# A change to a kernel

A Trainium2 kernel in raw Bass. Each change is traced through the code before it is run; then its result is given, and at the end why.

## The inputs

From the reference program:

~~~python
kernel_name = 'mk_xattn_ffn_d1_seqx_r4_0a30d2'
~~~

The reference program's inputs, by name, type and shape:

~~~text
x: float32 [128, 128, 256]
ctx_1024: float32 [128, 128, 256]
L0_xattn_wq: float32 [256, 256]
L0_xattn_wk: float32 [256, 256]
L0_xattn_wv: float32 [256, 256]
L0_xattn_wo: float32 [256, 256]
L0_ffn_W_in: float32 [256, 1024]
L0_ffn_b_in: float32 [1024]
L0_ffn_W_out: float32 [1024, 256]
L0_ffn_b_out: float32 [256]
~~~

## The kernel

This version passes the check below. Parts that the changes do not touch are left out, as marked.

~~~python
from contextlib import ExitStack
import concourse.bass as bass
from concourse import mybir
ALU = mybir.AluOpType
ACT = mybir.ActivationFunctionType
F32 = mybir.dt.float32
F16 = mybir.dt.float16
BF16 = mybir.dt.bfloat16
I16 = mybir.dt.int16
I32 = mybir.dt.int32
U32 = mybir.dt.uint32
AX_X = mybir.AxisListType.X
AX_XY = mybir.AxisListType.XY
P = 128
# ... lines 15 to 17 left out
KTOP = 4
UNROLL = 10
INT16 = 32767.0
INT8 = 127.0
TINY = 1e-8
EPS = 1e-5
SAVED = 6
PARTS_OF_F = ((0, 3), (3, 6), (6, 8))
# ... lines 26 to 32 stand in the diff
C_ID = C_DFT + P
# ... lines 34 to 41 stand in the diff
CORR_UP = W_UP * W_UP * Q_DOWN * G_UP
def by_head(a, axis):
    s = a.shape
    return a.reshape(s[:axis] + (HD, NH) + s[axis + 1:]).swapaxes(axis, axis + 1).reshape(s)
def constants():
    import numpy as np
    t = np.arange(P)
    f = np.arange(NF)
    table = np.zeros((P, C_ALL), np.float64)
    time = t % HD * NH + t // HD
    angle = 2 * np.pi * np.outer(t, f) / P
    table[:, C_DFT:C_DFT + NF] = np.cos(angle)
    table[:, C_DFT + NF:C_DFT + P] = -np.sin(angle)
    alternating = np.cos(np.pi * t)
    table[:, C_DFT] = 1 + alternating
    table[:, C_DFT + NF] = 1 - alternating
# ... lines 58 to 62 left out
    for n, m in enumerate((cos, -sin)):
        for b in range(2):
            inverse[b * NF:(b + 1) * NF, n, :] = m * G_UP
    inv16 = np.zeros((P, 2, 2, P), np.float16)
    inv16[:, 0] = inverse
    inv16[:, 1] = inverse - inv16[:, 0]
    table[:, C_DFT:C_DFT + P] = table[time, C_DFT:C_DFT + P]
    table[:, C_ID:C_ID + P] = np.eye(P)
# ... lines 71 to 79 stand in the diff
    FF = w_in.shape[0]
    DC = D // P
    FC = FF // P
    PAIRS = B // 2
    QUADS = B // 4
    assert L == P and DC == 2 and QUADS % 2 == 0
    x_v = x.rearrange("(n b) l d -> n l b d", b=2)
    out_q = out
    with ExitStack() as ctx:
        def sb(name, shape, dt):
            return ctx.enter_context(nc.sbuf_tensor(name, shape, dt))
        def sem(name):
            return ctx.enter_context(nc.semaphore(name))
        cst = sb("cst", [P, C_ALL], F32)
        dft = cst[:, C_DFT:C_DFT + P]
        ident = cst[:, C_ID:C_ID + P]
        mask = cst[:, C_MASK:C_MASK + 2]
        turn = cst[:, C_TURN:C_TURN + 1]
        inv16 = sb("inv16", [P, 2, 2, P], F16)
        win16 = sb("win16", [P, FC, DC, P], F16)
        wout16 = sb("wout16", [P, FC, D], F16)
        store_x = sb("store_x", [P, (QUADS + 2) * 1024], F32)
        w16 = store_x[:, 0:2048].bitcast(F16).rearrange("p (s w c n) -> p s w c n", s=2, w=4, c=DC)
# ... lines 103 to 117 stand in the diff
        hmax = sb("hmax", [P, QUADS, FC // 2], F32)
        win_max = sb("win_max", [P, FC], F32)
        win_up = sb("win_up", [P, FC], F32)
        wout_max = sb("wout_max", [P, FC], F32)
        wout_up = sb("wout_up", [P, FC], F32)
# ... lines 123 to 129 stand in the diff
        arena = sb("arena", [P, ARENA], F32)
        at = [0]
        def cut(n, words, shape):
            a = at[0]
            at[0] += n * words
            assert at[0] <= ARENA
            return [arena[:, a + k * words:a + (k + 1) * words].rearrange(shape[0], **shape[1]) for k in range(n)]
        PAIR = ("p (b d) -> p b d", dict(b=2))
# ... lines 138 to 170 left out
        raw = store_x[:, (QUADS + 2) * 1024 - 10240:(QUADS + 2) * 1024]
        w_in_raw = raw[:, 0:2048].rearrange("p (c d) -> p c d", c=FC)
        w_out_raw = raw[:, 2048:4096].rearrange("p (c n) -> p c n", c=FC)
# ... lines 174 to 176 left out
        minus_mean = raw[:, 7168:7168 + P]
# ... lines 178 to 188 left out
        bank = [ctx.enter_context(nc.psum_tensor(f"bank{n}", [P, 512], F32)) for n in range(8)]
        hot = bank[2][:, 0:2 * P].rearrange("p (g r k) -> p g r k", g=4, r=HD)
        small = lambda a, n: bank[2][:, 2 * P + a:2 * P + a + n].rearrange("p (g k) -> p g k", g=4)
        head_dim_i = small(0, 16).bitcast(I32)
        rsum = small(16, 4)
        rsum_of = small(20, 8)
        four = lambda n: bank[n][:, :].rearrange("p (c b l) -> p c b l", c=2, b=2)
        corr = lambda g: bank[5 + g % 2][:, g // 2 * P:(g // 2 + 1) * P]
        pair = lambda n: bank[n][:, :].rearrange("p (b d) -> p b d", b=2)
        names = """const_in direct_in w_in_loaded w_out_in b_in_in b_out_in w_in_scaled ln1_stats
            ln2_stats v_done q_done vt_out q_out terms_done sums_done inv_done sc_top hd_done
            top_done shift_done exp_done mt_out ot_done ot_out ot_low sum_high cs_ready ct_high
# ... lines 201 to 213 stand in the diff
        s_x1_st = [sem(f"s_x1_st{n}") for n in range(2)]
        s_x1_ld = [sem(f"s_x1_ld{n}") for n in range(2)]
        s_h_st = [sem(f"s_h_st{n}") for n in range(2)]
        s_h_ld = [sem(f"s_h_ld{n}") for n in range(4)]
        s_xt = [sem(f"s_xt{n}") for n in range(3)]
        s_out = [sem(f"s_out{n}") for n in range(2)]
        def wait(eng, s, n):
# ... lines 221 to 233 left out
        def _(sp):
            def rows(v, p):
                if isinstance(p, int):
                    return v[p]
                names = "abcde"[:len(v.shape) - 1]
                return v[(bass.ds(p, 1),) + (slice(None),) * (len(v.shape) - 1)].rearrange(
                    f"n {' '.join(names)} -> (n {names[0]}) {' '.join(names[1:])}")
            def load_x(p):
                wait(sp, S["x1_done"], p - (UNROLL - 1))
                sp.dma_start(xin[p % UNROLL], x_v[p]).then_inc(s_x_in[p % UNROLL], 16)
            def load_turned(p):
                wait(sp, S["ct_ready"], p)
                sp.dma_start(cturn, ctx_turned[p]).then_inc(s_t_in, 16)
            def load_x_turned(p):
                wait(sp, S["xt_ready"], p)
                sp.dma_start(xturn, x_turned[p]).then_inc(s_xt_in, 16)
            def store_x1(p):
                wait(sp, S["x1_done"], p + 1)
# ... lines 252 to 259 stand in the diff
                    store_x1(t - 7)
                if active(t, 0) and t > 0:
                    load_turned(t)
                if active(t, 0) and t > 0:
# ... lines 264 to 277 stand in the diff
                step(t)
            store_x1(PAIRS - 8)
            load_turned(PAIRS - 1)
            load_x(PAIRS - 1)
            store_x1(PAIRS - 7)
            load_x_turned(PAIRS - 1)
            store_x1(PAIRS - 6)
# ... lines 285 to 289 left out
            for m in range(2):
                sp.wait_ge(s_x1_st[m], 16 * (PAIRS // 2))
            def store_hidden(q, m):
                sp.wait_ge(S["b_gelu"], q * FC + (FC + SAVED))
                sp.dma_start(h_dram[q], halls[m].rearrange("p f t -> p (f t)")).then_inc(s_h_st[m], 16)
            def load_hidden(q, m, part):
                n = m * 2 + part
                if isinstance(q, int) and q < 2 and part == 0:
                    sp.wait_ge(s_h_st[m], 16)
                wait(sp, S["c_hq"], (q - 2) * 3 + (part + 1))
                sp.dma_start(hidden_in[n], rows(h_dram, q)[:, part * 1536:(part + 1) * 1536]).then_inc(s_h_ld[n], 16)
            def load_x1(q, m):
                wait(sp, s_out[m], 16 * ((q - m) // 2) if isinstance(q, int) else (q - m) * 8)
                sp.dma_start(yq[m], rows(x1_dram, q)).then_inc(s_x1_ld[m], 16)
            def store(q, m):
                wait(sp, S["c_out"], (q + 1) * 2)
                sp.dma_start(rows(out_q, q), yq[m]).then_inc(s_out[m], 16)
            def turn_x(q):
                sp.wait_ge(S["xlo_done"], q + 1)
                wait(sp, S["b_mm"], (q - 2) * FC)
                sp.dma_start_transpose(xt[q % 3].rearrange("p s n c t -> p (s n c) t"), xq[:, q].rearrange("p s k -> p (s k)")).then_inc(s_xt[q % 3], 16)
            sp.wait_ge(s_win, 16)
            for q in range(QUADS - 2):
                turn_x(q + 2)
                store_hidden(q, q % 2)
            for m, part in ((0, 0), (0, 1), (1, 0)):
                load_hidden(m, m, part)
            store_hidden(QUADS - 2, 0)
            store_hidden(QUADS - 1, 1)
            sp.wait_ge(S["b_gelu"], (QUADS + 1) * FC)
            load_hidden(1, 1, 1)
# ... lines 321 to 326 stand in the diff
                for part in range(2):
                    load_hidden(q, m, part)
            load_quad(2, 0)
            load_quad(3, 1)
            store(0, 0)
            with sp.Fori(1, QUADS // 2 - 1) as i:
                for m in range(2):
# ... lines 334 to 336 left out
            load_x1(QUADS - 2, 0)
            store(QUADS - 3, 1)
            load_x1(QUADS - 1, 1)
            store(QUADS - 2, 0)
            store(QUADS - 1, 1)
            for m in range(2):
                sp.wait_ge(s_out[m], 16 * (QUADS // 2))
        @block.tensor
        def _(pe):
            def spread_over_partitions(k, values):
                return nc.tensor.transpose(bank[5][:, k * P:(k + 1) * P], values.broadcast_to([P, P]), ident)
            PARTS = ((0, 0), (1, 0), (0, 1))
            def mean_of_wq():
                pe.wait_ge(S["center"], 1)
                pe.wait_ge(s_w_in[0], 16)
# ... lines 352 to 357 stand in the diff
                pe.wait_ge(S["ct_ready"], p + 1)
                wait(pe, S["qf_out"], upto(p) if taken is None else taken)
                for b in range(2):
                    for c in range(DC):
                        for k, (i, j) in enumerate(PARTS):
                            last = nc.tensor.matmul(bank[1][:, b * D:(b + 1) * D], ct16[:, i, c, b * P:(b + 1) * P], w16[:, j, 3, c, :],
                                                    start=c == 0 and k == 0, stop=c == DC - 1 and k == 2)
                last.then_inc(S["kp_done"], 1)
            def project_q(p, taken=None):
# ... lines 367 to 369 left out
                wait(pe, S["kf_out"], upto(p + 1) if taken is None else taken)
                for b in range(2):
                    for c in range(DC):
                        for k, (i, j) in enumerate(PARTS):
                            last = nc.tensor.matmul(bank[1][:, b * D:(b + 1) * D], xt16[:, i, c, b * P:(b + 1) * P], w16[:, j, 0, c, :],
                                                    start=c == 0 and k == 0, stop=c == DC - 1 and k == 2)
                last.then_inc(S["qp_done"], 1)
            def dft_k(p):
                if p == 0:
                    pe.wait_ge(S["const_in"], 16)
                pe.wait_ge(S["kf_out"], p + 1)
                wait(pe, S["terms_done"], p)
                for r in range(2):
                    for b in range(2):
                        last = nc.tensor.matmul(bank[3][b * NF:(b + 1) * NF, r * D:(r + 1) * D], dft[:, r * NF:(r + 1) * NF], kf[:, b, :],
                                                start=True, stop=True)
                last.then_inc(S["k_done"], 1)
            def dft_q(p):
# ... lines 388 to 391 left out
                for r in range(2):
                    for b in range(2):
                        last = nc.tensor.matmul(bank[4][b * NF:(b + 1) * NF, r * D:(r + 1) * D], dft[:, r * NF:(r + 1) * NF], qf[:, b, :],
                                                start=True, stop=True)
                last.then_inc(S["q_done"], 1)
            def project_v(p, taken=None):
# ... lines 398 to 401 left out
                wait(pe, S["ot_out"], upto(p - 3) if taken is None else taken)
                for e in range(DC):
                    for c in range(DC):
                        for k, (i, j) in enumerate(PARTS):
                            last = nc.tensor.matmul(bank[7][:, e * D:(e + 1) * D], w16[:, j, 1, c, e * P:(e + 1) * P],
                                                    ct16[:, i, c, :], start=c == 0 and k == 0, stop=c == DC - 1 and k == 2)
                last.then_inc(S["v_done"], 1)
            def attend(p, taken=None):
# ... lines 410 to 412 left out
                wait(pe, S["vt_out"], upto(p + 4) if taken is None else taken)
# ... lines 414 to 417 left out
            def project_out(p):
# ... lines 419 to 421 left out
                wait(pe, S["x1_done"], p)
# ... lines 423 to 428 left out
            def inverse(p):
# ... lines 430 to 433 left out
                for e in range(DC):
                    for k in range(2):
                        for l, (i, j) in enumerate(PARTS):
                            for b in range(2):
                                half_of = slice(b * NF, (b + 1) * NF)
                                last = nc.tensor.matmul(bank[5 + b][:, e * P:(e + 1) * P], cs16[half_of, i, k, e * P:(e + 1) * P],
                                                        inv16[half_of, j, k, :], start=k == 0 and l == 0, stop=k == 1 and l == 2)
                last.then_inc(S["inv_done"], 1)
            def turn_early(n):
                pe.wait_ge(S["xn1_done"], n + 1)
                pe.wait_ge(S[("qf_out", "terms_done", "q_out", "top_done")[n]], PAIRS)
                if n == 0:
                    pe.wait_ge(S["kf_out"], PAIRS)
                for b in range(2):
# ... lines 448 to 453 stand in the diff
                    project_v(t)
# ... lines 455 to 462 stand in the diff
                if active(t, 0):
                    dft_k(t)
                    dft_q(t)
                if active(t, 1):
                    inverse(t - 1)
            for t in range(PAIRS - 2):
                step(t)
# ... lines 470 to 490 left out
            turn_early(0)
            turn_early(1)
            attend(PAIRS - 1, PAIRS)
            project_out(PAIRS - 2)
            turn_early(2)
            turn_early(3)
            project_out(PAIRS - 1)
# ... lines 498 to 506 stand in the diff
                        pe.wait_ge(S[("xhi_done", "xlo_done")[s]], q + 1)
                    for c in range(DC):
                        last = nc.tensor.matmul(bank[f][:, :].rearrange("p (n t) -> p n t", n=4), win16[:, f, c, :], xt[q % 3][:, s, :, c, :],
                                                start=s == 0 and c == 0, stop=s == 1 and c == DC - 1)
                return last
            pe.wait_ge(S["x_scale"], 1)
            pe.wait_ge(s_win, 16)
            for q in range(QUADS):
                if q > 1:
                    pe.wait_ge(s_xt[q % 3], 16 * ((q - 2) // 3 + 1))
                for f in range(FC):
# ... lines 518 to 525 stand in the diff
                    if f in HIGH_ON_ACT[m]:
                        wait(pe, S["c_hi_act"], act_high(pairs, m, f))
                    else:
                        wait(pe, S["c_hi_dve"], dve_high(pairs, m, f))
                    for s in range(2):
                        if s == 1:
                            wait(pe, S["c_lo"], q * FC + (f + 1))
# ... lines 533 to 544 stand in the diff
            with pe.Fori(1, QUADS // 2) as i:
                output(i * 2, 0, i)
                output(i * 2 + 1, 1, i)
        @block.scalar
# ... lines 549 to 555 stand in the diff
                    act.wait_ge(S["w_centred"], 1)
                else:
                    act.wait_ge(s_w_in[n], 16)
                nc.scalar.activation(w16[:, 0, n], w_attn_raw[:, n], ACT.Copy, scale=W_UP).then_inc(S["w_high"], 1)
            def exponent(p):
                act.wait_ge(S["shift_done"], p + 1)
                wait(act, S["mul_done"], p - 1)
                wait(act, S["ssum_done"], p - 1)
                nc.scalar.activation(ex[p % 2], shift, ACT.Exp, scale=1.0 / CORR_UP).then_inc(S["exp_done"], 1)
            def take_k(p):
                act.wait_ge(S["kp_done"], p + 1)
                wait(act, S["k_done"], p)
                copy(kf.rearrange("p b e -> p (b e)"), bank[1][:, :], "kf_out")
# ... lines 569 to 579 left out
            def take_v(p):
# ... lines 581 to 583 left out
                nc.scalar.activation(xnt[:, p].rearrange("p b d -> p (b d)"), bank[7][:, :], ACT.Copy, scale=1.0 / W_UP).then_inc(S["vt_out"], 1)
            def high_ct(p):
                act.wait_ge(s_t_in, p * 16 + 16)
                wait(act, S["v_done"], p)
                wait(act, S["kp_done"], p)
# ... lines 589 to 593 left out
            def take_q(p):
                act.wait_ge(S["q_done"], p + 1)
                wait(act, S["terms_done"], p)
                nc.scalar.activation(qs[:, 0:2, :].rearrange("p r e -> p (r e)"), bank[4][:, :], ACT.Copy, scale=Q_DOWN)
                nc.scalar.activation(qs[:, 2, :], bank[4][:, 0:D], ACT.Copy, scale=turn).then_inc(S["q_out"], 1)
# ... lines 599 to 612 left out
            def high_ot(p):
                act.wait_ge(S["ot_done"], p + 1)
                wait(act, S["y_done"], p - 1)
                copy(ot16[p % 2][:, 0].rearrange("p c b l -> p (c b l)"), bank[7][:, :], "ot_high")
            def take_ot(p):
                act.wait_ge(S["ot_high"], p + 1)
                wait(act, S["ot_low"], p - 1)
                copy(ot32[p % 2].rearrange("p c b l -> p (c b l)"), bank[7][:, :], "ot_out")
            def take_early(n):
                act.wait_ge(S["turned_early"], n + 1)
                if n == 0:
                    act.wait_ge(S["k_done"], PAIRS)
# ... lines 625 to 627 left out
                copy(early[:, n // 2, n % 2 * 2:n % 2 * 2 + 2], bank[EARLY_BANK[n]][:, :].rearrange("p (b c l) -> p b c l", b=2, c=DC), "early_out")
            def scaled_w_in(f):
                if f == 0:
                    act.wait_ge(S["w_in_scaled"], 1)
                nc.scalar.activation(w_in_i[:, f, :], w_in_raw[:, f, :], ACT.Copy, scale=win_up[:, f:f + 1]).then_inc(S["w_in_i"], 1)
            def stage_w_in(k):
                act.wait_ge(S["w_in_i"], 2 * k + 2)
                copy(w_in_q[:, 2 * k:2 * k + 2, :], w_in_i[:, 2 * k:2 * k + 2, :], "w_in_staged")
            def scaled_w_out(f):
                if f == 0:
                    act.wait_ge(S["w_out_scaled"], 1)
                nc.scalar.activation(w_out_i[:, f, :], w_out_raw[:, f, :], ACT.Copy, scale=wout_up[:, f:f + 1]).then_inc(S["w_out_i"], 1)
            def stage_w_out(k):
# ... lines 641 to 655 stand in the diff
                    spread_blocks(t - 4)
                if active(t, 1):
                    take_k(t - 1)
                    take_v(t - 1)
                if active(t, 6):
# ... lines 661 to 666 stand in the diff
                    exponent(t - 3)
                if active(t, 1):
                    take_q_scaled(t - 1)
                if active(t, 4):
                    high_ot(t - 4)
                if active(t, 0):
                    high_xt(t)
                if active(t, 4):
                    take_ot(t - 4)
# ... lines 676 to 682 stand in the diff
                weights(t)
            for t in range(PAIRS - 1):
                step(t)
            take_k(PAIRS - 2)
            normalize2(PAIRS - 7)
            exponent(PAIRS - 4)
            high_ct(PAIRS - 1)
# ... lines 690 to 726 left out
            def gelu(dst, b, f, done):
                nc.scalar.activation(dst, bank[b][:, :], ACT.Gelu, bias=b_in_sb[:, f:f + 1],
# ... lines 729 to 744 left out
            with act.Fori(1, QUADS // 2) as i:
# ... lines 746 to 748 left out
            def to_int(q, m, part):
                a, b = PARTS_OF_F[part]
                wait(act, S["c_lo"], (q - 1) * FC + b)
# ... lines 752 to 758 left out
            def high(q, f):
                if isinstance(q, int) and q == 0 and f in (1, 6):
                    act.wait_ge(s_h_st[f // 6], 16 * (QUADS // 2))
                act.wait_ge(S["c_hq"], q * 3 + (sum(f >= b for _, b in PARTS_OF_F) + 1))
                wait(act, S["c_f"], (q - 1) * FC + (f + 1))
# ... lines 764 to 779 left out
            with act.Fori(1, QUADS // 2 - 1) as i:
                quad(i * 2, 0)
                quad(i * 2 + 1, 1)
            quad(QUADS - 2, 0)
            quad(QUADS - 1, 1, False)
        @block.gpsimd
        def _(pool):
# ... lines 787 to 790 left out
            def scale_both(p):
# ... lines 792 to 802 left out
                if ln2:
                    nc.gpsimd.tensor_scalar(nm[m], mv[m][:, 0, :, 0:1], -1.0, None, ALU.mult)
                nc.gpsimd.tensor_scalar(rs[m][:, a:b], mv[m][:, a:b, :, 1:2], EPS, None, ALU.add).then_inc(S["ln_pow"], 1)
# ... lines 806 to 808 left out
                if ln2:
# ... lines 810 to 812 left out
                    last = nc.gpsimd.tensor_tensor(nm[m], nm[m], rs[m][:, 0], ALU.mult)
                last.then_inc(S["scales_done"], 1)
            def add_terms(p):
                pool.wait_ge(S["terms_done"], p + 1)
                wait(pool, S["cs_ready"], p)
                nc.gpsimd.tensor_tensor(csum, prod[:, :, 0, :], prod[:, :, 1, :], ALU.add).then_inc(S["sums_done"], 1)
            def low_cs(p):
                pool.wait_ge(S["sum_high"], p + 1)
                nc.gpsimd.tensor_tensor(cs16[:, 1], csum, cs16[:, 0], ALU.subtract).then_inc(S["cs_ready"], 1)
            def low_ot(p):
                pool.wait_ge(S["ot_out"], p + 1)
                nc.gpsimd.tensor_tensor(ot16[p % 2][:, 1], ot32[p % 2], ot16[p % 2][:, 0], ALU.subtract).then_inc(S["ot_low"], 1)
            def low_ct(p):
                pool.wait_ge(S["ct_high"], p + 1)
                nc.gpsimd.tensor_tensor(ct16[:, 1], cturn, ct16[:, 0], ALU.subtract).then_inc(S["ct_ready"], 1)
            def low_xt(p):
                pool.wait_ge(S["xt_high"], p + 1)
                nc.gpsimd.tensor_tensor(xt16[:, 1], xturn, xt16[:, 0], ALU.subtract).then_inc(S["xt_ready"], 1)
            def take_shift(p):
# ... lines 832 to 837 stand in the diff
                if active(t, 3):
                    low_cs(t - 3)
                if active(t, 1):
                    low_xt(t - 1)
                if active(t, 5):
                    low_ot(t - 5)
                scale_both(t - 6)
                if active(t, 2):
# ... lines 846 to 851 stand in the diff
            low_cs(PAIRS - 4)
            low_xt(PAIRS - 2)
            scale_both(PAIRS - 7)
            take_shift(PAIRS - 4)
            low_ot(PAIRS - 6)
            add_terms(PAIRS - 3)
            low_ct(PAIRS - 1)
# ... lines 859 to 868 left out
            low_ot(PAIRS - 4)
            scale_both(PAIRS - 5)
            take_shift(PAIRS - 1)
            low_ot(PAIRS - 3)
            scale_both(PAIRS - 4)
            low_ot(PAIRS - 2)
            scale_both(PAIRS - 3)
# ... lines 876 to 908 stand in the diff
            chain = [0]
            def link(ins):
                chain[0] += 1
                ins.then_inc(S["w_scale_chain"], 1)
                dve.wait_ge(S["w_scale_chain"], chain[0])
            def largest_w(raw, top_, k):
                V.tensor_reduce(top_[:, 2 * k:2 * k + 2], raw[:, 2 * k:2 * k + 2, :], AX_X, ALU.max, apply_absolute_value=True).then_inc(S["w_scale_chain"], 1)
                chain[0] += 1
            def scales(top_, up):
                dve.wait_ge(S["w_scale_chain"], chain[0])
                link(V.tensor_scalar(top_[:, :], top_[:, :], TINY, None, ALU.max))
                link(V.reciprocal(up[:, :], top_[:, :]))
                return V.tensor_scalar(up[:, :], up[:, :], INT8, None, ALU.mult)
            def center_wq():
                dve.wait_ge(S["w_mean"], 1)
                V.tensor_tensor(w_attn_raw[:, 0], w_attn_raw[:, 0], bank[4][:, 0:D].unsqueeze(1).broadcast_to([P, DC, D]), ALU.add).then_inc(S["w_centred"], 1)
            def low_w(n, k):
                flat = lambda v: v.rearrange("p c n -> p (c n)")
                dve.wait_ge(S["w_high"], k + 1)
                if n == 0:
# ... lines 929 to 946 stand in the diff
                dve.wait_ge(s_x_in[p % UNROLL], 16 * (p // UNROLL + 1))
                wait(dve, S["ln1_stats"], p)
                for b in range(2):
                    last = V.bn_stats(st1[:, b, :], xin[p % UNROLL][:, b, :])
                last.then_inc(S["ln_chain"], 1)
            def moments1(p):
                dve.wait_ge(S["ln_chain"], p + 1)
# ... lines 954 to 957 left out
            def one_hot(p):
                dve.wait_ge(S["hd_done"], p + 1)
                V.tensor_tensor(hot, cst[:, C_HD:C_HD + HD].unsqueeze(1).unsqueeze(3).broadcast_to([P, 4, HD, KTOP]),
                                head_dim_i.unsqueeze(2).broadcast_to([P, 4, HD, KTOP]), ALU.is_equal).then_inc(S["hot_done"], 1)
            def sum_ex(p):
                dve.wait_ge(S["exp_done"], p + 1)
                V.tensor_reduce(ssum, ex[p % 2], AX_X, ALU.add).then_inc(S["ssum_done"], 1)
            def weigh_hot(p):
                dve.wait_ge(S["exp_done"], p + 1)
                dve.wait_ge(S["hot_done"], p + 1)
                V.tensor_tensor(hot, hot, ex[p % 2].unsqueeze(2).broadcast_to([P, 4, HD, KTOP]), ALU.mult).then_inc(S["mul_done"], 1)
            def invert_sum(p):
                dve.wait_ge(S["ssum_done"], p + 1)
                wait(dve, S["rsum_done"], p)
                V.reciprocal(rsum, ssum).then_inc(S["rsum_chain"], 1)
            def mask_sum(p):
                dve.wait_ge(S["rsum_chain"], p + 1)
                wait(dve, S["w2_done"], p)
                V.tensor_tensor(rsum_of, rsum.broadcast_to([P, 4, 2]), mask.unsqueeze(1).broadcast_to([P, 4, 2]), ALU.mult).then_inc(S["rsum_done"], 1)
            def sum_hot(p):
                dve.wait_ge(S["mul_done"], p + 1)
                wait(dve, S["w2_done"], p)
                V.tensor_reduce(wmix, hot, AX_X, ALU.add).then_inc(S["wsum_done"], 1)
            def spread_weights(p):
# ... lines 982 to 984 left out
                V.tensor_tensor(wmask, wmix.unsqueeze(2).broadcast_to([P, 4, 2, HD]), rsum_of.unsqueeze(3).broadcast_to([P, 4, 2, HD]),
                                ALU.mult).then_inc(S["w2_done"], 1)
            def turn_weights(p):
                dve.wait_ge(S["w2_done"], p + 1)
                wait(dve, S["mt_out"], p)
                V.transpose(blocks.rearrange("p g k -> p (g k)"), wmask.rearrange("p g j r -> p (g j r)")).then_inc(S["bt_done"], 1)
            def products(p):
                dve.wait_ge(S["k_done"], p + 1)
                dve.wait_ge(S["q_out"], p + 1)
                wait(dve, S["cs_ready"], p)
                ps = bank[3][:, :].rearrange("p (r e) -> p r e", r=2)
                V.tensor_tensor(prod[:, 0, :, :], qs[:, 0:2, :], ps, ALU.mult)
                V.tensor_tensor(prod[:, 1, :, :], qs[:, 1:3, :], ps, ALU.mult).then_inc(S["terms_done"], 1)
            def residual(p):
                dve.wait_ge(S["y_done"], p + 1)
                wait(dve, s_x1_st[p % 2], p // 2 * 16)
                wait(dve, S["xn1_done"], p - 1)
                V.scalar_tensor_tensor(x1[p % 2], pair(0), 1.0 / W_UP, xin[p % UNROLL], ALU.mult, ALU.add).then_inc(S["x1_done"], 1)
            def statistics2(p):
                dve.wait_ge(S["x1_done"], p + 1)
# ... lines 1005 to 1031 left out
            V.memset(minus_mean, -1.0 / D).then_inc(S["center"], 1)
# ... lines 1033 to 1159 left out
            def then(ins):
                sc[0] += 1
                ins.then_inc(S["sc_chain"], 1)
                dve.wait_ge(S["sc_chain"], sc[0])
            dve.wait_ge(S["xmax_part"], PAIRS)
            V.tensor_reduce(xm_part, xmax[:, :], AX_X, ALU.max).then_inc(S["xm_ready"], 1)
            for m in range(2):
                dve.wait_ge(s_x1_st[m], 16 * (PAIRS // 2))
            dve.wait_ge(S["xmax_all"], 1)
            then(V.tensor_reduce(one[:, 0:2], bank[5][:, 0:2 * P].rearrange("p (k j) -> p k j", k=2), AX_X, ALU.max))
            then(V.tensor_scalar(x_amax, x_amax, TINY, None, ALU.max))
            then(V.reciprocal(x_up, x_amax))
            V.tensor_scalar(x_up, x_up, INT16, None, ALU.mult).then_inc(S["x_scale"], 1)
            dve.wait_ge(S["x_scale"], 1)
            def round_x(q):
# ... lines 1175 to 1182 left out
                V.tensor_scalar(xi, src, x_up, None, ALU.mult).then_inc(S["xi_done"], 1)
# ... lines 1184 to 1186 left out
                V.tensor_tensor(low, xi, high, ALU.subtract).then_inc(S["xlo_done"], 1)
            round_x(0)
            then(V.tensor_scalar(z_scale[:, :], win_max[:, :], x_amax, 1.0 / INT8, ALU.mult, ALU.mult))
            V.tensor_scalar(z_scale[:, :], z_scale[:, :], 1.0 / INT16, None, ALU.mult).then_inc(S["x_scale"], 1)
            then(V.reciprocal(wo_topr, wo_top))
            then(V.tensor_scalar(wout_rel[:, :], wout_max[:, :], wo_topr, None, ALU.mult))
# ... lines 1193 to 1202 left out
            for q in range(QUADS):
                if q + 2 < QUADS:
                    round_x(q + 2)
                largest(q, q % 2)
            dve.wait_ge(S["b_max"], QUADS * FC // 2)
            V.tensor_reduce(hm_part, hmax[:, :, :], AX_XY, ALU.max).then_inc(S["hmax_part"], 1)
            dve.wait_ge(S["hmax_all"], 1)
            then(V.tensor_reduce(h_amax, bank[5][:, 0:P], AX_X, ALU.max))
            then(V.tensor_scalar(h_amax, h_amax, TINY, None, ALU.max))
            then(V.reciprocal(h_up, h_amax))
# ... lines 1213 to 1219 stand in the diff
                        dve.wait_ge(s_h_st[0], 16 * (QUADS // 2))
                    dve.wait_ge(S["c_hq"], q * 3 + (sum(f >= b for _, b in PARTS_OF_F) + 1))
                    wait(dve, S["c_f"], (q - 1) * FC + (f + 1))
                    V.tensor_scalar(gbuf[:, 0, f, :], hq[:, f, :], wout_rel[:, f:f + 1], None, ALU.mult).then_inc(S["c_hi_dve"], 1)
                def rest(f):
                    if f in HIGH_ON_ACT[m]:
                        wait(dve, S["c_hi_act"], act_high(pairs, m, f))
                    else:
                        wait(dve, S["c_hi_dve"], dve_high(pairs, m, f))
                    V.scalar_tensor_tensor(gbuf[:, 1, f, :], hq[:, f, :], wout_rel[:, f:f + 1], gbuf[:, 0, f, :],
                                           ALU.mult, ALU.subtract).then_inc(S["c_lo"], 1)
# ... lines 1231 to 1237 left out
            def finish(q, m, j):
                if j == 0:
                    wait(dve, s_x1_ld[m], 16 * ((q - m) // 2 + 1) if isinstance(q, int) else (q - m) * 8 + 16)
                    dve.wait_ge(S["c_f"], (q + 1) * FC)
                V.scalar_tensor_tensor(yq[m][:, j * 512:(j + 1) * 512], bank[m * 2 + j][:, :], y_scale, yq[m][:, j * 512:(j + 1) * 512],
                                       ALU.mult, ALU.add).then_inc(S["c_out"], 1)
            round_h(0, 0, 0, False)
            round_h(1, 1, 0)
            with dve.Fori(1, QUADS // 2) as i:
                round_h(i * 2, 0, i)
                round_h(i * 2 + 1, 1, i)
            for j in range(2):
                finish(QUADS - 1, 1, j)
_INS = ["x", "x_turned", "ctx_turned", "L0_xattn_wq", "L0_xattn_wk", "L0_xattn_wv", "L0_xattn_wo",
        "L0_ffn_W_in", "L0_ffn_b_in", "L0_ffn_W_out", "L0_ffn_b_out"]
def kernel(**inputs):
# ... lines 1254 to 1259 left out
    def turned(name):
        c = _np.asarray(inputs[name])
        return by_head(c, 1).reshape(c.shape[0] // 2, 2, P, 2, P).transpose(0, 4, 3, 1, 2).reshape(-1, P, 2, 2 * P)
    inputs = dict(inputs, x_turned=turned("x"), ctx_turned=turned("ctx_1024"))
    for name in _INS:
# ... lines 1265 to 1269 left out
        if name.endswith("wo"):
            a = by_head(a.reshape(2, P, 2 * P), 1).reshape(a.shape)
        if name[-2:] in ("wq", "wk", "wv"):
            a = a.reshape(2 * P, NH, 2, HD).transpose(0, 2, 1, 3).reshape(a.shape)
        a = _np.ascontiguousarray(a)
        arrays[f"in_{name}"] = a
        args.append(nc.dram_tensor(f"in_{name}", a.shape, _mybir.dt.from_np(a.dtype), kind="ExternalInput").ap())
    for name, table in zip(("table", "inverse_table"), constants()):
        arrays[name] = table
        args.append(nc.dram_tensor(name, table.shape, _mybir.dt.from_np(table.dtype), kind="ExternalInput").ap())
    shape = inputs["x"].shape
    args.append(nc.dram_tensor("out_0", (shape[0] // 4, P, 4 * shape[2]), _mybir.dt.float32, kind="ExternalOutput").ap())
    args.append(nc.dram_tensor("x1_scratch", (shape[0] // 4, P, 4 * shape[2]), _mybir.dt.float32, kind="Internal").ap())
    args.append(nc.dram_tensor("hidden_scratch", (shape[0] // 4, P, SAVED * 4 * P), _mybir.dt.float32, kind="Internal").ap())
    xattn_ffn_kernel(nc, *args)
    y = _run(nc, [arrays], core_ids=[0]).results[0]["out_0"]
    y = y.reshape(shape[0] // 4, NH, HD, 4, shape[2]).transpose(0, 3, 2, 1, 4)
    return _np.ascontiguousarray(y.reshape(shape))
~~~

## The check

Each version is built for the chip and then run in the instruction-level simulator with its race detector on. The run must end, and the outputs must be finite and agree with the reference within bounds. A version can fail by a data race, a semaphore race, a deadlock, NaN or inf, wrong values, a read of memory that it has not written, or a refusal by the build. The simulator fills memory that was never written with NaN and refuses most reads of bytes that still belong to an earlier tile.

## Change 1, to the kernel above

~~~diff
--- before.py
+++ after.py
@@ -26,7 +26,7 @@
 HIGH_ON_ACT = ((1, 3, 5, 6, 7), (1, 3, 4, 5, 6, 7))
 HIGHS = sum(len(v) for v in HIGH_ON_ACT)
 FINISH_AFTER = {4: 0, 6: 1}
-W_STEP = 6
+W_STEP = 4
 AHEAD = 5
 EARLY_BANK = (1, 3, 4, 6)
 C_DFT = 0
@@ -34,8 +34,7 @@
 C_MASK = C_ID + P
 C_HD = C_MASK + 2
 C_TURN = C_HD + HD
-C_ROW = C_TURN + 1
-C_ALL = C_ROW + 6
+C_ALL = C_TURN + 1
 W_UP = 64.0
 Q_DOWN = 2.0 ** -22
 G_UP = P / 2.0
@@ -71,9 +70,6 @@
     table[:, C_MASK:C_MASK + 2] = (t[:, None] // HD % 2) == np.arange(2)
     table[:, C_HD:C_HD + HD] = (t[:, None] - np.arange(HD)) % HD
     table[:, C_TURN] = np.where(t % NF == 0, Q_DOWN, -Q_DOWN)
-    for k in range(9):
-        table[k, C_ROW + k % 3] = 1.0
-        table[k, C_ROW + 3 + k // 3] = 1.0
     return table.astype(np.float32), inv16
 def xattn_ffn_kernel(nc, x, x_turned, ctx_turned, wq, wk, wv, wo, w_in, b_in, w_out, b_out, table, inv_table, out, x1_dram, h_dram):
     B, L, D = x.shape
@@ -103,15 +99,6 @@
         xnt = store_x[:, 2048:(QUADS + 2) * 1024].rearrange("p (n b d) -> p n b d", n=PAIRS, b=2)
         xq = store_x[:, 2048:(QUADS + 2) * 1024].bitcast(F16).rearrange("p (q s k) -> p q s k", q=QUADS, s=2)
         kept = store_x[:, 1024:(QUADS + 1) * 1024].rearrange("p (q f t) -> p q f t", q=QUADS, f=FC - SAVED)
-        bias_f = store_x[:, 0:256]
-        bias_rest = store_x[:, 256:512]
-        bias_part = store_x[:, 512:640].bitcast(BF16)
-        bias_rows = store_x[:, 640:768].bitcast(BF16)
-        bias_cut = store_x[:, 768:896].bitcast(BF16)
-        y_rows = store_x[:, 896:960].bitcast(BF16)
-        y_part = store_x[:, 960:962].bitcast(BF16)
-        y_rest = store_x[:, 964:967]
-        y_col = store_x[:, 968:971]
         b_in_sb = sb("b_in_sb", [P, FC], F32)
         b_out_sb = sb("b_out_sb", [P, D], F32)
         xmax = sb("xmax", [P, PAIRS], F32)
@@ -123,7 +110,6 @@
         wout_rel = sb("wout_rel", [P, FC], F32)
         z_scale = sb("z_scale", [P, FC], F32)
         one = sb("one", [P, 12], F32)
-        y_inv = one[:, 10:11]
         x_amax, wo_top, x_up, h_amax, h_up, y_scale, wo_topr, wo_part, xm_part, hm_part = [
             one[:, n:n + 1] for n in range(10)]
         ARENA = 14848
@@ -201,13 +187,14 @@
             ct_ready w_high w_split y_done x1_done xn1_done xmax_part x_chain ln_chain sc_chain
             xm_ready xmax_all x_scale hot_done ssum_done mul_done rsum_done wsum_done ot_high
             xi_done xhi_done xlo_done b_mm b_gelu b_max hmax_part hmax_all h_scale c_hq c_hi_act
-            c_hi_dve c_lo c_f c_out y_inverse bias_chain bias_ready kp_done kf_out k_done w2_done
+            c_hi_dve c_lo c_f c_out  kp_done kf_out k_done w2_done
             rsum_chain mt_zero half_ready center w_mean w_centred w_in_i w_in_staged w_out_scaled
             w_out_i wout_ready qp_done qf_out xt_high xt_ready ln_pow scales_done bt_done
             turned_early early_out w_scale_chain""".split()
         S = {n: sem("s_" + n) for n in names}
         s_x_in = [sem(f"s_x_in{n}") for n in range(UNROLL)]
         s_t_in = sem("s_t_in")
+        s_bias = sem("s_bias")
         s_xt_in = sem("s_xt_in")
         s_win = sem("s_win")
         s_w_in = [sem(f"s_w_in{n}") for n in range(4)]
@@ -252,8 +239,8 @@
                 sp.dma_start(x1_dram[p // 2, :, p % 2 * 2 * D:(p % 2 + 1) * 2 * D], x1[p % 2].rearrange("p b d -> p (b d)")).then_inc(s_x1_st[p % 2], 16)
             load_turned(0)
             load_x_turned(0)
+            load_x(0)
             sp.dma_start(cst[:, :], table).then_inc(S["const_in"], 16)
-            load_x(0)
             sp.dma_start(inv16[:, :, :, :], inv_table).then_inc(S["direct_in"], 16)
             def step(t):
                 if active(t, 7):
@@ -264,14 +251,14 @@
                     load_x_turned(t)
                 if active(t, 0) and t > 0:
                     load_x(t)
+                if t == 1:
+                    sp.dma_start(w_in_raw, w_in.rearrange("(c p) d -> p c d", p=P)).then_inc(S["w_in_loaded"], 16)
                 if t == 2:
-                    sp.dma_start(w_in_raw, w_in.rearrange("(c p) d -> p c d", p=P)).then_inc(S["w_in_loaded"], 16)
+                    sp.dma_start(w_out_raw, w_out.rearrange("(c p) n -> p c n", p=P)).then_inc(S["w_out_in"], 16)
                 if t == 3:
-                    sp.dma_start(w_out_raw, w_out.rearrange("(c p) n -> p c n", p=P)).then_inc(S["w_out_in"], 16)
-                if t == 4:
                     sp.dma_start(b_in_sb[:, :], b_in.rearrange("(c p) -> p c", p=P), allow_slow_non_contiguous=True).then_inc(S["b_in_in"], 16)
                     sp.dma_start(b_out_sb[:, :], b_out.rearrange("(a n) -> a n", a=1).broadcast_to([P, D])).then_inc(S["b_out_in"], 16)
-                if t == W_STEP + 14:
+                if t == W_STEP + 16:
                     sp.wait_ge(S["w_in_staged"], FC // 2)
                     sp.dma_start_transpose(win16.rearrange("p f c n -> p (f c) n"), w_in_q.rearrange("p c d -> p (c d)")).then_inc(s_win, 16)
             for t in range(PAIRS - 1):
@@ -321,6 +308,7 @@
             for m in range(2):
                 sp.wait_ge(s_h_st[m], 16 * (QUADS // 2))
             sp.wait_ge(S["b_max"], QUADS * FC // 2)
+            sp.wait_ge(s_bias, 16 * QUADS)
             load_x1(0, 0)
             load_x1(1, 1)
             def load_quad(q, m):
@@ -352,6 +340,10 @@
                 for c in range(DC):
                     last = nc.tensor.matmul(bank[4][:, 0:D], minus_mean, w_attn_raw[:, 0, c, :], start=c == 0, stop=c == DC - 1)
                 last.then_inc(S["w_mean"], 1)
+            def keep_warm(n, k, table_of=None):
+                lhs, rhs = (minus_mean, minus_mean) if table_of is None else (inv16[:, 0, 0, :], inv16.rearrange("p s k t -> p (s k t)"))
+                for _ in range(k):
+                    nc.tensor.matmul(bank[n][:, 0:rhs.shape[-1]], lhs, rhs, start=True, stop=True)
             def project_k(p, taken=None):
                 if p == 0:
                     pe.wait_ge(S["w_split"], 1)
@@ -448,6 +440,9 @@
                     for c in range(DC):
                         last = nc.tensor.transpose(bank[EARLY_BANK[n]][:, (b * DC + c) * P:(b * DC + c + 1) * P], xnt[:, n, b, c * P:(c + 1) * P], ident)
                 last.then_inc(S["turned_early"], 1)
+            pe.wait_ge(S["center"], 1)
+            keep_warm(3, 10)
+            mean_of_wq()
             def step(t):
                 if active(t, 0):
                     project_k(t)
@@ -455,8 +450,6 @@
                 if active(t, 4):
                     project_out(t - 4)
                 if active(t, 0):
-                    if t == 0:
-                        mean_of_wq()
                     project_q(t)
                 if active(t, 3):
                     attend(t - 3)
@@ -498,9 +491,11 @@
             pe.wait_ge(S["top_done"], PAIRS)
             pe.wait_ge(S["w_out_scaled"], 1)
             spread_over_partitions(1, wo_part)
+            pe.wait_ge(S["x1_done"], PAIRS)
+            keep_warm(0, 13, inv16)
             pe.wait_ge(S["xm_ready"], 1)
             spread_over_partitions(0, xm_part).then_inc(S["xmax_all"], 1)
-            pe.wait_ge(S["x1_done"], PAIRS)
+            keep_warm(0, 8, inv16)
             def hidden(q, f):
                 for s in range(2):
                     if q < 2:
@@ -518,8 +513,10 @@
                     pe.wait_ge(S["b_gelu"], q * FC + (f + 1))
                     hidden(q, f).then_inc(S["b_mm"], 1)
             pe.wait_ge(S["b_gelu"], (QUADS + 1) * FC)
+            keep_warm(0, 4, inv16)
             pe.wait_ge(S["hmax_part"], 1)
             spread_over_partitions(0, hm_part).then_inc(S["hmax_all"], 1)
+            keep_warm(0, 10, inv16)
             def output(q, m, pairs):
                 wait(pe, S["c_out"], (q - 1) * 2)
                 for f in range(FC):
@@ -533,12 +530,7 @@
                         for k in range(4):
                             last = nc.tensor.matmul(bank[m * 2 + k // 2][:, k % 2 * D:(k % 2 + 1) * D], gbuf[:, s, f, k * P:(k + 1) * P],
                                                     wout16[:, f, :], start=f == 0 and s == 0 and k % 2 == 0,
-                                                    stop=False, skip_group_check=True)
-                    if f == FC - 1:
-                        pe.wait_ge(S["bias_ready"], 1)
-                        for j in range(2):
-                            last = nc.tensor.matmul(bank[m * 2 + j][:, :].rearrange("p (b d) -> p b d", b=2), y_rows, bias_rows.unsqueeze(1).broadcast_to([P, 2, D]),
-                                                    start=False, stop=True, skip_group_check=True)
+                                                    stop=f == FC - 1 and s == 1, skip_group_check=True)
                     last.then_inc(S["c_f"], 1)
             output(0, 0, 0)
             output(1, 1, 0)
@@ -549,7 +541,7 @@
         def _(act):
             def copy(dst, src, done):
                 nc.scalar.activation(dst, src, ACT.Copy).then_inc(S[done], 1)
-            for n, w in ((3, wk), (1, wv), (0, wq), (2, wo)):
+            for n, w in ((3, wk), (0, wq), (1, wv), (2, wo)):
                 nc.scalar.dma_start(w_attn_raw[:, n, :, :], w.rearrange("(c p) n -> p c n", p=P)).then_inc(s_w_in[n], 16)
             def high_w(n):
                 if n == 0:
@@ -641,15 +633,11 @@
                 act.wait_ge(S["w_out_i"], 2 * k + 2)
                 copy(wout16[:, 2 * k:2 * k + 2, :], w_out_i[:, 2 * k:2 * k + 2, :], "wout_ready")
             def weights(t):
-                n = t - W_STEP - 6
-                if 0 <= n < 4:
-                    scaled_w_in(2 * n)
-                    scaled_w_in(2 * n + 1)
-                    stage_w_in(n)
-                if 8 <= n < 12:
-                    scaled_w_out(2 * (n - 8))
-                    scaled_w_out(2 * (n - 8) + 1)
-                    stage_w_out(n - 8)
+                k, r = (t - W_STEP) // 3, (t - W_STEP) % 3
+                if 0 <= k < 4:
+                    scaled_w_in(2 * k + r) if r < 2 else stage_w_in(k)
+                if 4 <= k < 8:
+                    scaled_w_out(2 * (k - 4) + r) if r < 2 else stage_w_out(k - 4)
             high_w(3)
             def step(t):
                 if active(t, 4):
@@ -661,6 +649,8 @@
                     normalize2(t - 6)
                 if active(t, 0):
                     high_ct(t)
+                    if t == 0:
+                        high_w(1)
                 if active(t, 2):
                     high_cs(t - 2)
                 if active(t, 3):
@@ -676,7 +666,6 @@
                 if active(t, 1):
                     take_q(t - 1)
                 if t == 0:
-                    high_w(1)
                     high_w(0)
                 if t == 1:
                     high_w(2)
@@ -832,6 +821,13 @@
                 pool.wait_ge(S["sc_top"], p + 1)
                 wait(pool, S["exp_done"], p)
                 nc.gpsimd.tensor_tensor(shift, top[p % 2][:, :, 0:KTOP], top[p % 2][:, :, 0:1].broadcast_to([P, 4, KTOP]), ALU.subtract).then_inc(S["shift_done"], 1)
+            def add_bias(q):
+                if q == 0:
+                    pool.wait_ge(S["b_out_in"], 16)
+                for m in range(2):
+                    pool.wait_ge(s_x1_st[m], 16 * (q + 1))
+                nc.gpsimd.dma_start(x1_dram[q].rearrange("l (n d) -> l n d", n=4), b_out_sb[:, :].unsqueeze(1).broadcast_to([P, 4, D]),
+                                    accum_op=ALU.add).then_inc(s_bias, 16)
             def step(t):
                 if active(t, 1):
                     low_ct(t - 1)
@@ -846,6 +842,9 @@
                     add_terms(t - 2)
                 if active(t, 3):
                     take_shift(t - 3)
+                q = (t - 9) // 2
+                if t % 2 == 0 and 0 <= q < QUADS - 4:
+                    add_bias(q)
             for t in range(PAIRS - 1):
                 step(t)
             low_ct(PAIRS - 2)
@@ -876,33 +875,8 @@
             low_ot(PAIRS - 1)
             scale_both(PAIRS - 2)
             scale_both(PAIRS - 1)
-            pool.wait_ge(S["xm_ready"], 1)
-            pool.wait_ge(S["b_out_in"], 16)
-            chained = [0]
-            def then(ins):
-                chained[0] += 1
-                ins.then_inc(S["bias_chain"], 1)
-                pool.wait_ge(S["bias_chain"], chained[0])
-            row = lambda k: cst[:, C_ROW + k:C_ROW + k + 1]
-            nc.gpsimd.memset(y_rows, 1.0)
-            then(nc.gpsimd.tensor_copy(bias_part, b_out_sb[:, :]))
-            nc.gpsimd.tensor_tensor(bias_f, b_out_sb[:, :], bias_part, ALU.subtract)
-            then(nc.gpsimd.tensor_scalar(bias_rows, bias_part, row(0), None, ALU.mult))
-            then(nc.gpsimd.tensor_copy(bias_part, bias_f))
-            nc.gpsimd.tensor_tensor(bias_rest, bias_f, bias_part, ALU.subtract)
-            then(nc.gpsimd.tensor_scalar(bias_cut, bias_part, row(1), None, ALU.mult))
-            then(nc.gpsimd.tensor_tensor(bias_rows, bias_rows, bias_cut, ALU.add))
-            then(nc.gpsimd.tensor_scalar(bias_cut, bias_rest, row(2), None, ALU.mult))
-            then(nc.gpsimd.tensor_tensor(bias_rows, bias_rows, bias_cut, ALU.add))
-            pool.wait_ge(S["y_inverse"], 1)
-            then(nc.gpsimd.tensor_copy(y_part[:, 0:1], y_inv))
-            then(nc.gpsimd.tensor_tensor(y_rest[:, 0:1], y_inv, y_part[:, 0:1], ALU.subtract))
-            then(nc.gpsimd.tensor_copy(y_part[:, 1:2], y_rest[:, 0:1]))
-            then(nc.gpsimd.tensor_tensor(y_part[:, 2:3], y_rest[:, 0:1], y_part[:, 1:2], ALU.subtract))
-            then(nc.gpsimd.tensor_tensor(y_col, y_part[:, 0:3], cst[:, C_ROW + 3:C_ROW + 6], ALU.mult))
-            then(nc.gpsimd.tensor_tensor(y_col[:, 0:1], y_col[:, 0:1], y_col[:, 1:2], ALU.add))
-            then(nc.gpsimd.tensor_tensor(y_col[:, 0:1], y_col[:, 0:1], y_col[:, 2:3], ALU.add))
-            nc.gpsimd.tensor_scalar(y_rows, y_rows, y_col[:, 0:1], None, ALU.mult).then_inc(S["bias_ready"], 1)
+            for q in range(QUADS - 4, QUADS):
+                add_bias(q)
         @block.vector
         def _(dve):
             V = nc.vector
@@ -929,18 +903,15 @@
                     dve.wait_ge(S["w_centred"], 1)
                 V.scalar_tensor_tensor(flat(w16[:, 1, n]), flat(w_attn_raw[:, n]), W_UP, flat(w16[:, 0, n]), ALU.mult, ALU.subtract).then_inc(S["w_split"], 1)
             def weights(t):
-                n = t - W_STEP
-                if n == 0:
+                if t == 2:
                     dve.wait_ge(S["w_in_loaded"], 16)
-                if n == 5:
+                    for k in range(4):
+                        largest_w(w_in_raw, win_max, k)
+                    scales(win_max, win_up).then_inc(S["w_in_scaled"], 1)
+                if t == 3:
                     dve.wait_ge(S["w_out_in"], 16)
-                if 0 <= n < 4:
-                    largest_w(w_in_raw, win_max, n)
-                if n == 4:
-                    scales(win_max, win_up).then_inc(S["w_in_scaled"], 1)
-                if 5 <= n < 9:
-                    largest_w(w_out_raw, wout_max, n - 5)
-                if n == 9:
+                    for k in range(4):
+                        largest_w(w_out_raw, wout_max, k)
                     link(scales(wout_max, wout_up))
                     V.tensor_reduce(wo_part, wout_max[:, :], AX_X, ALU.max).then_inc(S["w_out_scaled"], 1)
             def statistics1(p):
@@ -1213,7 +1184,6 @@
             V.tensor_scalar(h_up, h_up, INT16, None, ALU.mult).then_inc(S["h_scale"], 1)
             then(V.tensor_scalar(y_scale, h_amax, wo_top, 1.0 / INT8, ALU.mult, ALU.mult))
             then(V.tensor_scalar(y_scale, y_scale, 1.0 / INT16, None, ALU.mult))
-            V.reciprocal(y_inv, y_scale).then_inc(S["y_inverse"], 1)
             def round_h(q, m, pairs, has_output=True):
                 def high(f):
                     if isinstance(q, int) and q == 0 and f == 0:
~~~

### Trace

1. The diff, in its order.
- Constants: `W_STEP` goes 6 to 4. `C_ROW` and its table columns go, so `C_ALL = C_TURN + 1`.
- The `bias_*`/`y_*` views of `store_x` and `y_inv` go. Semaphores `y_inverse`, `bias_chain`, `bias_ready` go and `s_bias` arrives.
- SP: `load_x(0)` precedes the `cst` load; the w_in, w_out and bias loads move to t = 1, 2, 3; the transpose moves to `W_STEP + 16` = 20; a new `sp.wait_ge(s_bias, 16 * QUADS)` precedes `load_x1(0, 0)`.
- PE: `keep_warm` is added on banks 3 and 0; `mean_of_wq` moves before the loop; the bias matmul goes and `stop` changes.
- ACT: weight DMA order, place of `high_w(1)`, `weights` schedule.
- Pool: `add_bias(q)`, an accumulating DMA into `x1_dram`, in `step` and in the tail; the bias chain goes.
- DVE: `weights` is compressed into t = 2 and 3; `y_inv` goes.

2. Removed names. Does any printed line still use `C_ROW`, `y_inv`, `y_rows`, `bias_rows` or `bias_ready`? Their users were the Pool chain, the `output` bias matmul and the DVE reciprocal, all removed. `c_f` still rises once per f, because `last.then_inc(S["c_f"], 1)` remains on the final real matmul. The group now closes with `stop=f == FC - 1 and s == 1`. Closed.

3. Weight loads. w_in goes to `raw[:, 0:2048]` at SP step 1. DVE at t = 2 waits `w_in_loaded` 16, makes four reductions (chain +4), and `scales` waits `chain[0]`. At t = 3 the same happens for w_out, and `link` waits before `wo_part` is reduced. Every producer is counted before its reader. ACT: t = 4, 5 scale f = 0, 1 and t = 6 stages k = 0. k = 3 stages at t = 4 + 9 + 2 = 15, and SP waits `w_in_staged` at t = 20. w_out ends at k = 7, r = 2: t = 27. `xnt` shares bytes with `raw`, and its printed writer is `take_v`; the guards of the overlap are partly left out. Nothing printed breaks.

4. `mean_of_wq` before the loop. It waits `center` and `s_w_in[0]`; the DMA needs nothing from PE, and DVE raises `center` with a memset. Bank 4 is then read by `center_wq`, and `high_w(0)` waits `w_centred`. Can `dft_q(0)` overwrite bank 4 before that read? `qf` comes from a projection that uses `w16[:, j, 0]`, made after centring, so the data path orders it. The order of `high_w` stays 3, 1, 0, 2. Closed.

5. `keep_warm`. The first use reads `minus_mean` after `center` and writes bank 3 columns 0:128, before `dft_k` starts that bank with start=True. The later uses read `inv16`, loaded under `direct_in` and used through all the pairs, and write all 512 columns of bank 0, which is exactly one bank. `x1_done` at PAIRS covers the residual reads of bank 0. `b_gelu` at `(QUADS + 1) * FC` covers the hidden reads. After the last call, `output(0, …)` follows on PE, and the Trainium skill's PSUM page states that matmuls complete in program order. Closed.

6. `add_bias` data. `x1_dram[q]` is written by pairs 2q and 2q+1, each store raising `s_x1_st[p % 2]`; `pool.wait_ge(s_x1_st[m], 16 * (q + 1))` covers both. Could stores p and p+2 share increments in flight? `residual` has `wait(dve, s_x1_st[p % 2], p // 2 * 16)`, so the store of p+2 is issued only after that of p has fully landed. The accumulate is on Pool, which the Trainium skill's DMA page requires for accumulation; both sides are F32. `b_out_sb` is covered by the wait on `b_out_in`. Each q is a distinct DRAM region. No race here.

7. Count of the `s_bias` increments. The wait is 16 * QUADS, so `add_bias` must be called QUADS times. `xnt` has QUADS * 1024 words rearranged with n = PAIRS and 512 words per pair, hence PAIRS = 2 * QUADS. In `step`: `q = (t - 9) // 2`, `if t % 2 == 0 and 0 <= q < QUADS - 4`.
- t = 8: (-1)//2 = -1, none. t = 10: 1//2 = 0. t = 12: 3//2 = 1. Generally t = 2k gives q = k - 5.
- The loop is `for t in range(PAIRS - 1)`, so its last t is PAIRS - 2 = 2(QUADS - 1), giving q = QUADS - 6.
- q = QUADS - 5 would need t = 2 * QUADS = PAIRS, outside the loop.
- The tail is `for q in range(QUADS - 4, QUADS)`: QUADS - 4 through QUADS - 1.

For example with QUADS = 16: PAIRS = 32, last t = 30, q = (21)//2 = 10; the tail runs 12 to 15. q = 11 is never issued.

8. Is the missing quad added elsewhere? The Pool tail between the loop and `add_bias` is written as direct calls (`low_ct(PAIRS - 2)`, `low_cs(PAIRS - 4)`, …). Its left-out lines are untouched by the change, and `add_bias` exists only in the change, so they cannot name it. A further `step(PAIRS)` hidden there would repeat work already unrolled; no printed line shows one. Calls total (QUADS - 5) + 4 = QUADS - 1.

9. Consequence. Each DMA raises `s_bias` by 16, so it ends at 16 * (QUADS - 1). SP waits for 16 * QUADS and nothing else increments it. SP never reaches `load_x1(0, 0)`, `finish` on DVE waits for `s_x1_ld`, `c_out` stops, and PE's next `output` waits on `c_out`.

10. Could something fail before that? The accesses of steps 3 to 6 are ordered by printed waits, and the Pool waits at t = 10 need `store_x1(1)`, issued at SP step 8, so no earlier cycle appears. The missing increment is certain on every schedule, while a hidden-line race is only possible. The forecast is a hang at the `s_bias` wait; without it, quad QUADS - 5 would lack its bias.

Verdict before the run: it deadlocks (chance of passing: 4 in 100).

### Result

The version deadlocked.

~~~text
DeadlockException: Deadlock detected!
simulate(): machine quiescent with 41 timeline(s) still parked — deadlock:
  core 0 I-12270: parked on SemWait { wait: SyncWait { sync_type: semaphore, id: 211, ant_name: Some("s_h_ld0"), wait_mode: sem_ge_imm, wait_value: Some(32), wait_reg: None }, receive_overhead_ns: 8 }
  core 0 I-18681: parked on SemWait { wait: SyncWait { sync_type: semaphore, id: 207, ant_name: Some("s_x1_ld0"), wait_mode: sem_ge_imm, wait_value: Some(16), wait_reg: None }, receive_overhead_ns: 11 }
  core 0 I-18846: parked on SemWait { wait: SyncWait { sync_type: semaphore, id: 96, ant_name: Some("barrier_Pool_Activation_PE_DVE_SP_gather"), wait_mode: sem_ge_imm, wait_value: Some(4), wait_reg: None }, receive_overhead_ns: 8 }
  core 0 I-727: parked on SemWait { wait: SyncWait { sync_type: semaphore, id: 198, ant_name: Some("s_bias"), wait_mode: sem_ge_imm, wait_value: Some(512), wait_reg: None }, receive_overhead_ns: 0 }
  core 0 I-8979: parked on SemWait { wait: SyncWait { sync_type: semaphore, id: 157, ant_name: Some("s_c_hi_act"), wait_mode: sem_ge_imm, wait_value: Some(9), wait_reg: None }, receive_overhead_ns: 29 }
[cut]
~~~

## Trying a fix

Steps 7 to 9 found this fault. The message's `s_bias` wait for 512 is 16 * QUADS, so QUADS is 32 and 31 calls give 496; quad 27 is skipped. The tail must start at QUADS - 5, where its x1 stores can be awaited; lowering the wait would omit bias.

~~~diff
--- before.py
+++ after.py
@@ -876,5 +876,5 @@
             scale_both(PAIRS - 2)
             scale_both(PAIRS - 1)
-            for q in range(QUADS - 4, QUADS):
+            for q in range(QUADS - 5, QUADS):
                 add_bias(q)
         @block.vector
~~~

The loop issues quads 0 to 26 and the tail 27 to 31, so each quad gets its bias once and `s_bias` reaches 512. The Pool waits for quad 27's stores, which depend on nothing after the tail. The remaining risk is in `finish`, which the hang hid: what it reads after the changed `stop` flag and the `keep_warm` writes to bank 0, and the values of the accumulated bias. The printed waits order all three, so a pass is likely. Chance of passing: 90 in 100.

The patched version passed the check.

The run confirms that issuing quad 27 from the tail ends the deadlock; the patched version was not run on a chip. It cures the fault and keeps the accumulating DMA; no printed overlap is given up.

"The tail must start at QUADS - 5" is too strong: `q = (t - 8) // 2` would reach 27 at t = 62, untested. "The printed waits order all three" is false: no wait orders a `stop` flag or a value.

## Why change 1 failed

The rule that decides is in the code: the increments issued must reach the value waited for, and a guard's bound issues nothing for a trip that the loop never makes. Before the change no count per quad existed for the bias: it came through `bias_ready`, raised once by the Pool chain and awaited at 1.

A chip would hang too (not run), because the code itself never issues the increment.

The trace in hindsight. The forecast was right. Step 7 decided it: the loop ends at QUADS - 6, the tail starts at QUADS - 4.

Step 9 is false where it says "PE's next `output` waits on `c_out`". `output(1, 1, 0)` waits `(q - 1) * 2` = 0 there. The message lists `s_c_hi_act` at 9. With 5 entries for m = 0 and four of (1, 3, 4, 5), this is likely PE in that same output, at f = 5.

Step 1 is false where it says that the transpose moves: `W_STEP + 14` was 20 before the change and `W_STEP + 16` is 20 after it. Nothing in the fault turns on it.

Step 8 rested partly on left-out Pool lines; the deadlock at 512 settles that no hidden call adds the missing quad. Step 3 left some guards of the `raw` overlap unread, as it said, so step 10 claims too much where it says that the accesses of steps 3 to 6 are ordered by printed waits. The patched version supports that ordering in the simulator only.

To carry over. When work is split between a guarded loop step and a tail, run the loop's last trip to find the largest index really reached, not the guard's bound, and compare the total of increments with the wait.
